# A change to a kernel

A Trainium2 kernel in raw Bass. Each change is traced through the code before it is run; then its result is given, and at the end why.

## The inputs

From the reference program:

~~~python
kernel_name = 'mk_conv_attn_hybrid_d4_conv_nchw512_r2_e3ce12'
~~~

The reference program's inputs, by name, type and shape:

~~~text
x: float32 [4, 256, 32, 32]
L0_conv_g_w: float32 [1, 256]
L0_conv_g_b: float32 [1]
L0_conv_theta_w: float32 [1, 256]
L0_conv_theta_b: float32 [1]
L0_conv_phi_w: float32 [1, 256]
L0_conv_phi_b: float32 [1]
L0_conv_w_w: float32 [256, 1]
L0_conv_w_b: float32 [256]
L0_conv_bn_gamma: float32 [256]
L0_conv_bn_beta: float32 [256]
L0_conv_bn_mean: float32 [256]
L0_conv_bn_var: float32 [256]
L0_conv_fc1_w: float32 [32, 256]
L0_conv_fc2_w: float32 [256, 32]
L1_conv_Wq: float32 [256, 256]
L1_conv_Wkv: float32 [512, 256]
L1_conv_Wo: float32 [256, 256]
L1_conv_bo: float32 [256]
L2_attn_ip_w: float32 [256, 256]
L2_attn_ip_b: float32 [256]
L2_attn_fw_ln_g: float32 [2, 256]
L2_attn_fw_ln_b: float32 [2, 256]
L2_attn_fw_slow_w: float32 [2, 776, 256]
L2_attn_fw_out_w: float32 [2, 256, 256]
L2_attn_ff_ln_g: float32 [256]
L2_attn_ff_ln_b: float32 [256]
L2_attn_ff_w1: float32 [1024, 256]
L2_attn_ff_b1: float32 [1024]
L2_attn_ff_w2: float32 [256, 1024]
L2_attn_ff_b2: float32 [256]
L2_ffn_input_patterns: float32 [1024, 256]
L2_ffn_process_input_weights: float32 [512, 1024]
L2_ffn_process_values: float32 [512, 128]
L2_ffn_output_input_weights: float32 [1024, 128]
L2_ffn_output_patterns: float32 [1024, 256]
L3_attn_w_qkv: float32 [256, 768]
L3_attn_conv_w: float32 [8, 8]
L3_attn_conv_b: float32 [8]
L3_attn_bn_gamma: float32 [8]
L3_attn_bn_beta: float32 [8]
L3_attn_w_out: float32 [256, 256]
L3_attn_b_out: float32 [256]
L3_ffn_w1: float32 [8, 256, 512]
L3_ffn_b1: float32 [8, 512]
L3_ffn_w2: float32 [8, 512, 256]
L3_ffn_b2: float32 [8, 256]
L3_ffn_wg: float32 [256, 8]
L3_ffn_bg: float32 [8]
~~~

## The kernel

This version passes the check below. Parts that the changes do not touch are left out, as marked.

~~~python
from contextlib import ExitStack
import concourse.bass as bass
from concourse import mybir
ALU = mybir.AluOpType
ACT = mybir.ActivationFunctionType
AX = mybir.AxisListType
F32 = mybir.dt.float32
P = 128
B, C, HW = 4, 256, 1024
T = B * HW
CH = C // P
GROUP = 512
NG = T // GROUP
TILE = 128
NT = T // TILE
HEADS, DH = 8, 32
EPS = 1e-5
VEC = {n: i for i, n in enumerate([
    "w_w", "w_b", "bn_gamma", "bn_beta", "bn_mean", "bn_var", "bo", "ip_b", "fw_g0", "fw_b0",
    "fw_g1", "fw_b1", "ff_g", "ff_b", "ff_b2", "b_out", "bn3_gamma", "bn3_beta", "conv_b"])}
CONST = {n: i for i, n in enumerate([
    "ident", "ones", "gn_avg", "mkron", "one", "small", "off"])}
class Steps:
    def __init__(self, eng, sem):
        self.eng, self.sem, self.n = eng, sem, 0
    def clear(self):
        self.eng.sem_clear(self.sem)
        self.n = 0
    def mark(self, ins):
        ins.then_inc(self.sem, 1)
        self.n += 1
    def sync(self):
        self.eng.wait_ge(self.sem, self.n)
    def done(self, ins):
        ins.then_inc(self.sem, 1)
        self.n += 1
        self.eng.wait_ge(self.sem, self.n)
# ... lines 38 to 42 left out
class Core:
    def __init__(self, nc, ctx, d):
        self.nc, self.ctx, self.d, self.sems = nc, ctx, d, []
        self.X = self.sb("X", [P, CH, T])
# ... lines 47 to 50 left out
        self.psum = ctx.enter_context(nc.psum_tensor("psum", [P, 8, 512], F32))
        self.bank = [self.psum[:, i, :] for i in range(8)]
    def sb(self, name, shape, ctx=None):
        return (ctx or self.ctx).enter_context(self.nc.sbuf_tensor(name, shape, F32))
    def sem(self, name):
        self.sems.append(self.nc.alloc_semaphore(name=name))
        return self.sems[-1]
    @staticmethod
    def credit(eng, sem, n):
        eng.sem_inc(sem, n)
    def end_stage(self):
        self.nc.clear_and_free_semaphores(self.sems)
        self.nc.all_engine_barrier()
        self.sems = []
    def const(self, name, lo=0, hi=P):
        return self.K[lo:hi, CONST[name], :]
    def load_table(self, act, func):
        act.activation(self.warm[:, self.warmed:self.warmed + 1], self.K[:, 0, 0:1], func)
        self.warmed += 1
    def vec(self, name, half):
        return self.V[:, VEC[name], half:half + 1]
@stage
def load_stage(k):
    nc, d = k.nc, k.d
    s = k.sem("s_loaded")
    with nc.Block() as block:
        @block.sync
        def _(sp):
            sp.dma_start(k.K[:, :, :], d["const"]).then_inc(s, 16)
            sp.dma_start(k.V[:, :, :], d["vec"]).then_inc(s, 16)
            for h in range(CH):
                sp.dma_start(k.X[:, h, :].rearrange("p (b n) -> p b n", b=B),
                             d["x"][:, P * h:P * h + P, :].rearrange("b p n -> p b n")).then_inc(s, 16)
            sp.wait_ge(s, 16 * (2 + CH))
@stage
def conv_stage(k):
    nc, d, X = k.nc, k.d, k.X
    W = 14
    R = 32
    with ExitStack() as ctx:
        sb = lambda n, s: k.sb(n, s, ctx)
        rep = sb("c_rep", [P, 3, CH, P])
        rep_b = sb("c_rep_b", [P, 3])
        fc1 = sb("c_fc1", [P, CH, R])
# ... lines 95 to 124 stand in the diff
        with nc.Block() as block:
            @block.sync
            def _(sp):
                sp.dma_start(rep[:, :, :, :], d["rep"]).then_inc(s_w, 16)
                sp.dma_start(rep_b[:, :], d["rep_b"]).then_inc(s_w, 16)
                sp.dma_start(fc1[:, :, :], d["fc1"]).then_inc(s_w, 16)
                sp.dma_start(fc2[:, :], d["fc2"]).then_inc(s_w, 16)
                sp.dma_start(wv[:, :, :], d["wv"]).then_inc(s_w, 16)
                sp.dma_start(wo[:, :, :], d["wo"]).then_inc(s_w, 16)
# ... lines 134 to 162 stand in the diff
                    for o in range(CH):
                        for n in range(2):
                            for h in range(CH):
                                mm = pe.matmul(bank[base + 2 * o + n][:, 0:2 * W * W],
                                               w[:, h, P * o:P * o + P],
                                               src[:, h, 2 * n:2 * n + 2, :].rearrange("p b w -> p (b w)"),
                                               start=(h == 0), stop=(h == CH - 1))
                            mm.then_inc(sig, 1)
            @block.scalar
            def _(act):
# ... lines 173 to 192 stand in the diff
                            act.wait_ge(ready, 2 * o + n + 1)
                            act.activation(dst[:, o, 2 * n:2 * n + 2, :].rearrange("p b w -> p (b w)"),
                                           bank[base + 2 * o + n][:, 0:2 * W * W], ACT.Copy).then_inc(sig, 1)
# ... lines 196 to 202 stand in the diff
                own.done(dve.reciprocal(inv[:, 0, :], inv[:, 1, :]))
                own.done(dve.tensor_tensor(inv[:, 1, :], inv[:, 0, :], vec("bn_gamma"), ALU.mult))
                own.done(dve.tensor_tensor(inv[:, 2, :], inv[:, 1, :], vec("w_w"), ALU.mult))
                own.done(dve.tensor_scalar(inv[:, 2, :], inv[:, 2, :], 1.0 / HW, None, ALU.mult))
                own.done(dve.tensor_tensor(inv[:, 3, :], vec("w_b"), vec("bn_mean"), ALU.subtract))
# ... lines 208 to 263 stand in the diff
                for b in range(B):
                    for h in range(CH):
                        xs = X[:, h, b * HW:(b + 1) * HW].rearrange("p (r w) -> p r w", r=32)
                        o = om[:, h, b, :].rearrange("p (r w) -> p r w", r=W).unsqueeze(3).broadcast_to([P, W, W, 2])
                        for r in range(2):
                            v = xs[:, 2 + r:30:2, 2:30].rearrange("p r (w c) -> p r w c", c=2)
                            last = dve.tensor_tensor(v, v, o, ALU.add)
                last.then_inc(s_dch, 1)
                dve.wait_ge(s_dch, own.n + 1)
@stage
def norm_stage(k, name, src, dst, gain=None, shift=None):
    nc = k.nc
    SET = NG // 2
    with ExitStack() as ctx:
        sq = k.sb(f"{name}_sq", [P, SET, CH, GROUP], ctx)
        std = k.sb(f"{name}_std", [P, 2, GROUP], ctx)
        rstd = k.sb(f"{name}_rstd", [P, 2, GROUP], ctx)
        eps = k.sb(f"{name}_eps", [P, 1], ctx)
        s_eps, s_mean, s_cen, s_sq, s_msq, s_std, s_rstd, s_bc, s_out, s_shift = (
            k.sem(f"s_{name}_{n}") for n in "eps mean cen sq msq std rstd bc out shift".split())
        bank = k.bank
        at = lambda ap, g: ap[:, :, GROUP * g:GROUP * g + GROUP]
        both = lambda ap: ap.unsqueeze(1).broadcast_to([P, CH, GROUP])
        quarter = lambda j: slice(32 * j, 32 * j + 32)
        wide = lambda g: bank[4 + g % SET]
        with nc.Block() as block:
            @block.gpsimd
            def _(pool):
                pool.memset(eps[:, :], EPS).then_inc(s_eps, 1)
            @block.tensor
            def _(pe):
                def mean(g):
                    if g >= 2:
                        pe.wait_ge(s_cen, g - 1)
                    for h in range(CH):
                        mm = pe.matmul(bank[g % 2], k.const("ones"), src[:, h, GROUP * g:GROUP * g + GROUP],
                                       start=(h == 0), stop=(h == CH - 1))
                    mm.then_inc(s_mean, 1)
                def squares(b):
                    pe.wait_ge(s_sq, SET * b + SET)
                    for h in range(CH):
                        for j in range(SET):
                            mm = pe.matmul(bank[2 + b][quarter(j), :], k.const("ones")[:, 0:32], sq[:, j, h, :],
                                           start=(h == 0), stop=(h == CH - 1))
                    mm.then_inc(s_msq, 1)
                def spread(b):
                    pe.wait_ge(s_rstd, b + 1)
                    for j in range(SET):
                        if b:
                            pe.wait_ge(s_out, j + 1)
                        pe.matmul(wide(j), k.const("ident")[quarter(j), 32 * j:32 * j + 1].broadcast_to([32, P]),
# ... lines 315 to 325 left out
            def _(act):
                k.load_table(act, ACT.Sqrt)
                act.wait_ge(s_eps, 1)
                def square(g):
                    act.wait_ge(s_cen, g + 1)
                    act.activation(sq[:, g % SET, :, :], at(dst, g), ACT.Square).then_inc(s_sq, 1)
                def root(b):
                    act.wait_ge(s_msq, b + 1)
                    act.activation(std[:, b, :], bank[2 + b], ACT.Sqrt, bias=eps[:, :]).then_inc(s_std, 1)
                def move(g):
                    if shift is not None:
                        act.wait_ge(s_out, g + 1)
                        for h in range(CH):
                            to = at(dst, g)[:, h, :]
                            act.activation(to, to, ACT.Identity, bias=k.vec(shift, h)).then_inc(s_shift, 1)
                for b in range(2):
                    for g in range(SET * b, SET * b + SET):
                        square(g)
                    root(b)
# ... lines 345 to 349 left out
            def _(dve):
                def centre(g):
                    dve.wait_ge(s_mean, g + 1)
                    dve.tensor_tensor(at(dst, g), at(src, g), both(bank[g % 2]), ALU.subtract).then_inc(s_cen, 1)
                def invert(b):
                    dve.wait_ge(s_std, b + 1)
                    dve.reciprocal(rstd[:, b, :], std[:, b, :]).then_inc(s_rstd, 1)
                def scale(g):
                    dve.wait_ge(s_bc, g + 1)
                    dve.wait_ge(s_cen, g + 1)
                    if gain is None:
                        dve.tensor_tensor(at(dst, g), at(dst, g), both(wide(g)), ALU.mult).then_inc(s_out, 1)
                    else:
                        for h in range(CH):
                            to = at(dst, g)[:, h, :]
                            last = dve.scalar_tensor_tensor(to, to, k.vec(gain, h), wide(g), ALU.mult, ALU.mult)
                        last.then_inc(s_out, 1)
# ... lines 367 to 371 left out
                for g in range(SET):
                    scale(g)
                invert(1)
                for g in range(SET, NG):
                    scale(g)
                dve.wait_ge(s_out, NG)
@stage
def dense_stage(k, name, w_dram, src, dst, bias=None, add=False):
    nc = k.nc
    with ExitStack() as ctx:
        w = k.sb(f"{name}_w", [P, CH, C], ctx)
        s_w, s_mm, s_out = (k.sem(f"s_{name}_{n}") for n in "w mm out".split())
        bank = k.bank
        with nc.Block() as block:
# ... lines 386 to 389 left out
            def _(pe):
                pe.wait_ge(s_w, 16)
                with pe.Fori(0, NG // 2) as i:
                    for u in range(2):
                        pe.wait_ge(s_out, i * 4 + 2 * u + 2)
                        for o in range(CH):
                            for h in range(CH):
                                mm = pe.matmul(bank[2 * u + o][:, :], w[:, h, P * o:P * o + P],
                                               src[:, h, bass.ds(i * 2 * GROUP + u * GROUP, GROUP)],
# ... lines 399 to 401 left out
            def _(dve):
                k.credit(dve, s_out, 4)
                with dve.Fori(0, NG // 2) as i:
                    for u in range(2):
                        for o in range(CH):
                            dve.wait_ge(s_mm, i * 4 + 2 * u + o + 1)
                            to = dst[:, o, bass.ds(i * 2 * GROUP + u * GROUP, GROUP)]
# ... lines 409 to 417 left out
def ffn_stage(k, H, Y):
    nc, d = k.nc, k.d
    FF = 1024
    FT = FF // P
    with ExitStack() as ctx:
# ... lines 423 to 425 left out
        hid = k.sb("ff_hid", [P, 2, FT, GROUP], ctx)
        s_w, s_up, s_relu, s_down, s_out = (k.sem(f"s_ff_{n}") for n in "w up relu down out".split())
        bank = k.bank
        with nc.Block() as block:
# ... lines 430 to 435 left out
            def _(pe):
                pe.wait_ge(s_w, 48)
                with pe.Fori(0, NG // 2) as i:
                    for u in range(2):
                        for f in range(FT):
                            if f >= 4:
                                pe.wait_ge(s_relu, i * 2 * FT + u * FT + f - 3)
                            for h in range(CH):
                                mm = pe.matmul(bank[f % 4][:, :], w1[:, h, P * f:P * f + P],
                                               H[:, h, bass.ds(i * 2 * GROUP + u * GROUP, GROUP)],
# ... lines 446 to 449 left out
                        for o in range(CH):
                            for f in range(FT):
                                mm = pe.matmul(bank[4 + 2 * u + o][:, :], w2[:, f, P * o:P * o + P],
                                               hid[:, u, f, :], start=(f == 0), stop=(f == FT - 1))
# ... lines 454 to 475 left out
def fast_weight_stage(k, layer, H):
# ... lines 477 to 480 left out
    with ExitStack() as ctx:
        sb = lambda n, s: k.sb(f"{n_}_{n}", s, ctx)
# ... lines 483 to 503 left out
        (s_w, s_staged, s_pj0, s_pj1, s_dif, s_exp, s_qk, s_tr, s_trc, s_ga, s_gb, s_bg, s_l8, s_qm, s_lo,
         s_t, s_l2, s_tt, s_z, s_nt, s_y, s_r0, s_ap, s_rk, s_pu, s_pt, s_ptc,
         s_o, s_ra, s_u, s_ui, s_m, s_fin, s_hold, s_okk, s_oq, s_om, s_late, s_zero, s_in, s_zx, s_go, s_dch) = (k.sem(f"s_{n_}_{n}") for n in names)
        bank, psum = k.bank, k.psum
# ... lines 508 to 525 left out
        with nc.Block() as block:
# ... lines 527 to 550 left out
            def _(pool):
                off = k.const("off")[:, 0:DH].unsqueeze(1).broadcast_to([P, HEADS, DH])
                def fetch(i):
                    pool.tensor_copy(stage[:, :, :].rearrange("p h (b n) -> p h b n", b=B), tokens(i)).then_inc(s_staged, 1)
# ... lines 555 to 574 left out
            def _(pe):
# ... lines 576 to 587 left out
                def gram(half, sig):
                    for g in range(2):
                        for c in range(4):
                            for jb in range(2):
                                j = 2 * half + jb
                                at = 96 * (2 * g + half)
# ... lines 594 to 612 left out
                def read_state():
                    for c in range(B):
                        for g in range(2):
                            for j in range(4):
                                at = 256 + P * g + 32 * c
# ... lines 618 to 621 left out
                def inside():
                    for g in range(2):
                        for j in range(4):
                            at, n = 256 + P * g, place(g, j)
                            pe.matmul(bank[6][rows(j), at:at + P], U[:, n, :], intra[:, n, :], start=False, stop=(g == 1))
                def through_state(half):
                    for g in range(2):
                        for c in range(B):
                            for jb in range(2):
                                j = 2 * half + jb
                                at = 32 * (2 * g + half)
# ... lines 633 to 636 left out
                def new_state(half):
                    for c in (2 * half, 2 * half + 1):
                        for g in range(2):
                            for j in range(4):
                                at = 64 * half + 32 * g
# ... lines 642 to 645 left out
                def body(i, new, inv, sol, rec):
# ... lines 647 to 650 left out
                    if sol:
# ... lines 652 to 655 left out
                        pe.sem_inc(s_go, 1)
                        solve(z3x, given, s_y)
                    if rec:
# ... lines 659 to 661 left out
                        pe.sem_inc(s_go, 1)
# ... lines 663 to 668 left out
                    if inv:
# ... lines 670 to 672 left out
                        pe.sem_inc(s_go, 1)
                        product(l8, l8t)
                    if sol:
                        pe.wait_ge(s_nt, s + 1)
                        pe.wait_ge(s_r0, s + 1)
                        pe.sem_inc(s_go, 1)
                        solve(ntx, first, s_ap)
                    if rec:
                        pe.wait_ge(s_ra, r * 2 + 1)
                        pe.sem_inc(s_go, 1)
# ... lines 683 to 687 left out
                    if inv:
                        pe.wait_ge(s_l2, v + 1)
                        pe.sem_inc(s_go, 1)
                        product(z1, l2)
                    if sol:
                        pe.wait_ge(s_rk, s * 2 + 1)
                        pe.sem_inc(s_go, 1)
                        solve(ntx, later, s_ap)
                    if rec:
                        pe.wait_ge(s_u, r + 1)
                        pe.wait_ge(s_late, r * 16 + 16)
                        pe.sem_inc(s_go, 1)
                        read_state()
                    if inv:
                        pe.wait_ge(s_z, v * 2 + 1)
                        pe.sem_inc(s_go, 1)
                        product(z2, l2)
                    if rec:
# ... lines 706 to 708 left out
                        pe.sem_inc(s_go, 1)
                        new_state(0)
                    if inv:
                        pe.wait_ge(s_tt, v + 1)
                        pe.sem_inc(s_go, 1)
                        product(tt, l2)
                    if rec:
                        pe.wait_ge(s_ui, r * 2 + 1)
                        pe.sem_inc(s_go, 1)
# ... lines 718 to 723 left out
                    if sol:
                        pe.wait_ge(s_rk, s * 2 + 2)
                        pe.sem_inc(s_go, 1)
                        solve(ntx, later, s_ap)
                    if inv:
                        pe.wait_ge(s_z, v * 2 + 2)
                        pe.wait_ge(s_lo, v + 1)
                        pe.sem_inc(s_go, 1)
                        product(z3, loff)
                    if new:
                        pe.wait_ge(s_trc, i + 1)
                        pe.sem_inc(s_go, 1)
# ... lines 736 to 739 left out
                    if new:
                        pe.wait_ge(s_ga, i + 1)
                        pe.sem_inc(s_go, 1)
# ... lines 743 to 746 left out
            def _(act):
                def spread(to, of, scale, sig, at=rows):
                    for c in range(4):
                        last = act.activation(to[rows(c), :, at(c)], of[rows(c), :, :], ACT.Copy, scale=scale)
                    last.then_inc(sig, 1)
                def body(i, new, inv, sol, rec):
# ... lines 753 to 763 left out
                    if new:
# ... lines 765 to 767 left out
                        act.activation(eb[:, 0, :], bank[1][:, C:C + HEADS], ACT.Exp, scale=-1.0).then_inc(s_exp, 1)
# ... lines 769 to 807 left out
            def _(dve):
# ... lines 809 to 814 left out
                def less_max(i):
                    dve.wait_ge(s_pj0, i + 1)
                    own.done(dve.tensor_reduce(mx[:, :], groups(bank[0][:, :]), AX.X, ALU.max))
                    dve.tensor_tensor(groups(dif[:, :]), groups(bank[0][:, :]), wide(mx[:, :], 16),
                                      ALU.subtract).then_inc(s_dif, 1)
                def sums(i):
                    dve.wait_ge(s_exp, i + 1)
# ... lines 822 to 837 left out
                def lower(i):
# ... lines 839 to 848 left out
                    dve.sem_inc(s_bg, 1)
                    own.mark(dve.tensor_tensor(l8[:, :, :], bg[:, :, :], small(1, HEADS), ALU.mult))
                    own.done(dve.tensor_tensor(z1[:, :, :], small(2, HEADS), l8t[:, :, :], ALU.subtract))
                    dve.sem_inc(s_l8, 1)
                def causal(i):
# ... lines 854 to 858 left out
                    dve.sem_inc(s_qm, 1)
                def corrected(r):
                    dve.wait_ge(s_ra, r * 2 + 2)
                    dve.tensor_tensor(U[:, :, :].rearrange("p (b m) e -> p b (m e)", b=2),
                                      pu[:, :, :].rearrange("p (b m) e -> p b (m e)", b=2),
                                      psum[:, 6:8, 0:128], ALU.subtract).then_inc(s_u, 1)
# ... lines 865 to 872 left out
                def solved(s):
# ... lines 874 to 883 left out
                    dve.sem_inc(s_pu, 1)
# ... lines 885 to 917 left out
def add_stage(k, name, dst, src):
    nc = k.nc
    s = k.sem(f"s_{name}_add")
# ... lines 921 to 940 left out
def pattern_stage(k, H, unsure):
# ... lines 942 to 954 left out
    with ExitStack() as ctx:
        sb = lambda n, s: k.sb(f"pt_{n}", s, ctx)
# ... lines 957 to 971 left out
        slope = sb("slope", [P, 2]); minus = sb("minus", [P, 2]); rest = sb("rest", [P, 2])
        off = sb("off", [P, 2]); half = sb("half", [P, 2]); gain = sb("gain", [P, 2]); shift = sb("shift", [P, 2])
        at = sb("at", [P, 2]); mine = sb("mine", [P, 2, 8]); best = sb("best", [P, 2, 8]); kth = sb("kth", [P, 2, 2])
# ... lines 975 to 977 left out
        (s_w, s_num, s_a, s_g, s_k, s_t, s_tc, s_ag, s_agc, s_y, s_yc, s_cnt, s_begun, s_trial, s_top, s_ex,
         s_dch, s_pch) = (k.sem(f"s_pt_{n}") for n in (
             "w num a g k t tc ag agc y yc cnt begun trial top ex dch pch").split())
        bank, psum = k.bank, k.psum
# ... lines 982 to 1004 left out
        with nc.Block() as block:
# ... lines 1006 to 1015 left out
            def _(pool):
# ... lines 1017 to 1026 left out
                def narrow(j, c):
# ... lines 1028 to 1045 left out
                    pool.tensor_tensor(tb[:, n, :, 0], ends[0], ends[1], ALU.subtract).then_inc(s_trial, 1)
# ... lines 1047 to 1136 left out
            def _(act):
                def gelu(s, u):
# ... lines 1139 to 1143 left out
                    act.activation(acts[:, lane(j), u, 0:LAYERS[layer(j)][0]], src, ACT.Gelu,
                                   accum_out=total[:, lane(j), u:u + 1]).then_inc(s_g, 1)
# ... lines 1146 to 1153 left out
                def count(s, at):
# ... lines 1155 to 1162 left out
                    for u in range(2):
                        if n_count[j, c] > 1:
                            act.wait_ge(s_cnt, 2 * n_count[j, c] - 3 + u)
                        act.activation(signs[:, u, 0:n], acts[:, lane(j), u, 0:n], ACT.Sign,
                                       bias=tb[:, lane(j), u, 0:1],
                                       accum_out=tb[:, lane(j), u, 1:2]).then_inc(s_cnt, 1)
# ... lines 1169 to 1223 left out
            def _(dve):
# ... lines 1225 to 1232 left out
                def close(j):
                    n, keep, counts = LAYERS[layer(j)]
                    a = lambda u: acts[:, lane(j), u, 0:n]
                    if layer(j) == PROC:
                        dve.wait_ge(s_g, n_act(j - 1, 1))
                        for u in range(2):
                            dve.tensor_reduce(top[:, u:u + 1], a(u), AX.X, ALU.max, negate=True).then_inc(s_top, 1)
# ... lines 1240 to 1290 left out
def unsure_stage(k, unsure, flag):
    nc = k.nc
    s_sum, s_flag = k.sem("s_us_sum"), k.sem("s_us_flag")
# ... lines 1294 to 1306 left out
def search_stage(k, H):
# ... lines 1308 to 1311 left out
    with ExitStack() as ctx:
        sb = lambda n, s: k.sb(f"ps_{n}", s, ctx)
# ... lines 1314 to 1324 left out
        (s_w, s_staged, s_a, s_g, s_k, s_t, s_tc, s_p, s_gp, s_top, s_ex, s_kp, s_tp, s_tpc, s_ag, s_agc,
         s_o, s_go, s_ko, s_to, s_toc, s_y, s_x, s_dch) = (k.sem(f"s_ps_{n}") for n in (
             "w staged a g k t tc p gp top ex kp tp tpc ag agc o go ko to toc y x dch").split())
        bank, psum = k.bank, k.psum
        with nc.Block() as block:
# ... lines 1330 to 1335 left out
            def _(pool):
                with pool.Fori(0, NT) as i:
                    pool.wait_ge(s_a, i + 1)
                    pool.tensor_copy(stage[:, :, :], H[:, :, bass.ds(i * TILE, TILE)]).then_inc(s_staged, 1)
# ... lines 1340 to 1386 left out
            def _(act):
                flat = lambda ap: ap.rearrange("p b n -> p (b n)")
                k.credit(act, s_go, 1)
                with act.Fori(0, NT) as i:
# ... lines 1391 to 1397 left out
                    act.activation(ex[:, :], acts[:, 0:N_PROC], ACT.Exp, bias=top[:, 0:1]).then_inc(s_ex, 1)
# ... lines 1399 to 1407 left out
            def _(dve):
                own = Steps(dve, s_dch)
                def take(n, count, first=None):
                    own.done(dve.memset(best[:, :], 0.0))
                    for r in range(count // 8):
                        src = (left if r else acts)[:, 0:n]
                        own.done(dve.max(best[:, :], src))
                        if r == 0 and first is not None:
                            first()
                        own.done(dve.match_replace(left[:, 0:n], best[:, :], src, TAKEN))
# ... lines 1418 to 1441 left out
def head_mixing_stage(k, H):
# ... lines 1443 to 1448 left out
    TI = NB * NQ
    SCALE = float(DH) ** -0.5
    with ExitStack() as ctx:
        sb = lambda n, s: k.sb(f"hm_{n}", s, ctx)
# ... lines 1453 to 1473 left out
        st = sb("st", [P, 8, CH]); toff = sb("toff", [P, CH, B])
        names = ("w kron hb q q_act q_dve k k_ev v v_ev vs vs_ev qd s nm ex rinv mix aq cp sq run t ac pv pv_ev "
                 "tot var sd dch pch").split()
        (s_w, s_kron, s_hb, s_q, s_q_act, s_q_dve, s_k, s_k_ev, s_v, s_v_ev, s_vs, s_vs_ev, s_qd, s_s, s_nm, s_ex, s_rinv,
         s_mix, s_aq, s_cp, s_sq, s_run, s_t, s_ac, s_pv, s_pv_ev, s_tot, s_var, s_sd, s_dch, s_pch) = (
             k.sem(f"s_hm_{n}") for n in names)
        bank, psum = k.bank, k.psum
        flat2 = lambda ap: ap.rearrange("p b n -> p (b n)")
        with nc.Block() as block:
# ... lines 1483 to 1492 left out
            def _(pool):
# ... lines 1494 to 1506 left out
                with pool.Fori(0, B) as b:
                    pool.wait_ge(s_v, b + 1)
                    pool.tensor_copy(hb[:, :, :], H[:, :, bass.ds(b * HW, HW)]).then_inc(s_hb, 1)
# ... lines 1510 to 1520 left out
            def _(pe):
# ... lines 1522 to 1625 left out
                pe.wait_ge(s_run, B * TI + 1)
# ... lines 1627 to 1632 left out
            def _(act):
                k.load_table(act, ACT.Exp)
                with act.Fori(0, B) as b:
                    def exponentials(i, u):
                        act.wait_ge(s_nm, b * TI + i + 1)
                        act.activation(ex[:, u, :], flat2(psum[:, 2 * u:2 * u + 2, :]), ACT.Exp,
                                       bias=nm[:, u:u + 1], accum_out=rsum[:, u:u + 1]).then_inc(s_ex, 1)
                    def squares(i, u):
                        act.wait_ge(s_cp, b * TI + i + 2)
                        act.activation(junk[:, :], Aq[:, u, :], ACT.Square,
                                       accum_out=ssq[:, bass.ds(b * TI + i, 1)]).then_inc(s_sq, 1)
# ... lines 1644 to 1650 left out
                    for pr in range(NPAIR):
                        act.wait_ge(s_q, b * 8 + 2 * pr + 2)
                        act.activation(q[:, pr, 512:HW], bank[2 * pr + 1], ACT.Copy, scale=SCALE).then_inc(s_q_act, 1)
# ... lines 1654 to 1678 left out
                act.activation(st[:, 4, :], st[:, 3, :], ACT.Sqrt).then_inc(s_sd, 1)
            @block.vector
            def _(dve):
# ... lines 1682 to 1687 left out
                with dve.Fori(0, B) as b:
                    def maxima(i, u):
                        dve.wait_ge(s_s, b * TI + i + 3)
                        dve.tensor_reduce(nm[:, u:u + 1], flat2(psum[:, 2 * u:2 * u + 2, :]),
                                          AX.X, ALU.max, negate=True).then_inc(s_nm, 1)
                    def inverse(i, u):
                        dve.wait_ge(s_ex, b * TI + i + 1)
                        dve.reciprocal(rinv[:, u:u + 1], rsum[:, u:u + 1]).then_inc(s_rinv, 1)
                    def running(i, u):
                        dve.wait_ge(s_cp, b * TI + i + 2)
                        dve.wait_ge(s_run, b * TI + i + 1)
                        dve.tensor_scalar(plus[:, :], Aq[:, u, :], cbcol[:, :], sums[:, :],
                                          ALU.add, ALU.add, accum_out=sums[:, :]).then_inc(s_run, 1)
# ... lines 1701 to 1744 left out
                dve.wait_ge(s_sq, B * TI)
                dve.tensor_reduce(ssum[:, :], ssq[:, :], AX.X, ALU.add).then_inc(s_dch, 1)
# ... lines 1747 to 1751 left out
                cb = k.V[:, VEC["conv_b"], :]
# ... lines 1753 to 1757 left out
                dve.tensor_scalar(st[:, 3, :], st[:, 2, :], EPS, None, ALU.add).then_inc(s_var, 1)
# ... lines 1759 to 1771 left out
def expert_stage(k, H):
    nc, d, X = k.nc, k.d, k.X
    E, F = 8, 512
    FT = F // P
# ... lines 1776 to 1778 left out
    S = NS * NH
# ... lines 1780 to 1782 left out
    with ExitStack() as ctx:
        sb = lambda n, s: k.sb(f"ex_{n}", s, ctx)
# ... lines 1785 to 1788 left out
        before = sb("before", [P, P])
# ... lines 1790 to 1798 left out
        at = ctx.enter_context(nc.sbuf_tensor("ex_at", [P, 2, NT], U32))
        gate = sb("gate", [P, 2, NT])
        m1 = sb("m1", [P, TPH]); gs = sb("gs", [P, TPH])
        xs = sb("xs", [P, 4, C]); xt = sb("xt", [P, 2, CH, P])
# ... lines 1803 to 1807 left out
        (s_w, s_wz, s_zero, s_zeroed, s_lg, s_sub, s_exp, s_mask, s_pre, s_place, s_tt, s_ttc, s_sent0, s_sent1, s_xt,
         s_xtc, s_up, s_h, s_turn, s_relu, s_down, s_y, s_half, s_acc, s_fold, s_out, s_dch) = (
             k.sem(f"s_ex_{n}") for n in names)
        s_sent = (s_sent0, s_sent1)
        s_x, s_st, s_got = ([k.sem(f"s_ex_{n}{r}") for r in range(4)] for n in ("x", "st", "got"))
        bank = k.bank
# ... lines 1814 to 1818 left out
        with nc.Block() as block:
            @block.sync
            def _(sp):
# ... lines 1822 to 1831 left out
                def load(hh, s, r):
                    sp.dma_start(xs[:, r, :], rows_in[hh][bass.ds(s * P, P), :]).then_inc(s_x[r], 16)
                def keep(hh, s, r):
                    sp.wait_ge(s_y, s + (2 + hh * NS))
                    sp.dma_start(rows_out[hh][bass.ds(s * P, P), :], ys[:, r, :]).then_inc(s_st[r], 16)
# ... lines 1837 to 1879 left out
            def _(pe):
# ... lines 1881 to 1895 left out
                def prefix(hh):
# ... lines 1897 to 1899 left out
                    pe.matmul(bank[6 + hh][:, P:2 * P], k.const("one"), m, start=True, stop=True).then_inc(s_pre, 1)
# ... lines 1901 to 1966 left out
            def _(act):
                for hh in range(NH):
                    act.wait_ge(s_sub, hh + 1)
                    act.activation(ge[:, TPH * hh:TPH * hh + TPH, :], cmp_[:, :, :], ACT.Exp).then_inc(s_exp, 1)
# ... lines 1971 to 1975 left out
                with act.Fori(0, S // 2) as j:
                    for u in range(2):
# ... lines 1978 to 1980 left out
                        for f in range(FT):
                            last = act.activation(ht[:, u, f, :], bank[4 + u][:, P * f:P * f + P], ACT.Relu,
# ... lines 1983 to 2204 left out
    for row, (n, keep, slope) in enumerate(((1024, 128, 2.884), (512, 64, 2.884), (1024, 128, 3.3))):
# ... lines 2206 to 2249 left out
~~~

## The check

Each version is built for the chip and then run in the instruction-level simulator with its race detector on. The run must end, and the outputs must be finite and agree with the reference within bounds. A version can fail by a data race, a semaphore race, a deadlock, NaN or inf, wrong values, a read of memory that it has not written, or a refusal by the build. The simulator fills memory that was never written with NaN and refuses most reads of bytes that still belong to an earlier tile.

## Change 1, to the kernel above

~~~diff
--- before.py
+++ after.py
@@ -95,30 +95,30 @@
         fc2 = sb("c_fc2", [R, C])
         wv = sb("c_wv", [P, CH, C])
         wo = sb("c_wo", [P, CH, C])
-        G = sb("c_G", [P, HW])
-        TH = sb("c_TH", [P, HW])
-        J = sb("c_J", [P, HW])
+        G = sb("c_G", [P, 2, HW])
+        TH = sb("c_TH", [P, 2, HW])
+        J = sb("c_J", [P, 512])
         inv = sb("c_inv", [P, 4, CH])
-        dot = sb("c_dot", [P, 4])
-        slope = sb("c_slope", [P, CH])
-        pooled = sb("c_pooled", [P, CH])
-        psum_x = sb("c_psum_x", [P, CH])
-        hid = sb("c_hid", [R, 1])
-        gate = sb("c_gate", [P, 3, CH])
-        st = sb("c_st", [P, CH, 2, 6])
-        mv = sb("c_mv", [P, CH, 2])
-        gs = sb("c_gs", [P, 2 * CH])
-        gr = sb("c_gr", [P, 2 * CH])
-        gv = sb("c_gv", [P, 6, CH])
-        ca = sb("c_ca", [P, 32, 15])
+        dot = sb("c_dot", [P, B, 4])
+        slope = sb("c_slope", [P, B, CH])
+        pooled = sb("c_pooled", [P, B, CH])
+        psum_x = sb("c_psum_x", [P, B, CH])
+        hid = sb("c_hid", [R, B])
+        gate = sb("c_gate", [P, B, 3, CH])
+        st = sb("c_st", [P, B, CH, 2, 6])
+        mv = sb("c_mv", [P, B, CH, 2])
+        gs = sb("c_gs", [P, B, 2 * CH])
+        gr = sb("c_gr", [P, B, 2 * CH])
+        gv = sb("c_gv", [P, B, 6, CH])
+        ca = sb("c_ca", [P, CH, 32, 15])
         cb = sb("c_cb", [P, 32, W])
         cc = sb("c_cc", [P, 15, W])
-        cd = sb("c_cd", [P, W, W])
+        cd = sb("c_cd", [P, CH, W, W])
         pg = sb("c_pg", [P, CH, B, W * W])
         vm = sb("c_vm", [P, CH, B, W * W])
         om = sb("c_om", [P, CH, B, W * W])
-        s_w, s_map, s_th, s_pool, s_fc1, s_hid, s_fc2, s_exp, s_gst, s_gavg, s_gvar, s_gsd, s_pg, s_img = (
-            k.sem("s_c_" + n) for n in "w map th pool fc1 hid fc2 exp gst gavg gvar gsd pg img".split())
+        s_w, s_map, s_th, s_pool, s_fc1, s_hid, s_fc2, s_exp, s_gst, s_gavg, s_gvar, s_gsd, s_pg, s_joint = (
+            k.sem("s_c_" + n) for n in "w map th pool fc1 hid fc2 exp gst gavg gvar gsd pg joint".split())
         s_var, s_std, s_vps, s_vm, s_ops, s_om, s_dch = (
             k.sem("s_c_" + n) for n in "var std vps vm ops om dch".split())
         bank = k.bank
@@ -134,29 +134,45 @@
             @block.tensor
             def _(pe):
                 pe.wait_ge(s_w, 96)
-                with pe.Fori(0, B) as b:
-                    pe.wait_ge(s_img, b + 1)
+                def maps(b):
+                    if b:
+                        pe.wait_ge(s_joint, b)
                     for n in range(2):
                         for q in range(3):
                             for h in range(CH):
                                 mm = pe.matmul(bank[3 * n + q][:, :], rep[:, q, h, :],
-                                               X[:, h, bass.ds(b * HW + n * 512, 512)],
+                                               X[:, h, b * HW + n * 512:b * HW + n * 512 + 512],
                                                start=(h == 0), stop=(h == CH - 1))
                     mm.then_inc(s_map, 1)
+                def squeeze(b):
                     pe.wait_ge(s_pool, b + 1)
+                    if b >= 2:
+                        pe.wait_ge(s_gvar, b - 1)
                     for h in range(CH):
-                        mm = pe.matmul(bank[6][0:R, 0:1], fc1[:, h, :], pooled[:, h:h + 1],
+                        mm = pe.matmul(bank[6][0:R, b:b + 1], fc1[:, h, :], pooled[:, b, h:h + 1],
                                        start=(h == 0), stop=(h == CH - 1))
                     mm.then_inc(s_fc1, 1)
                     pe.wait_ge(s_hid, b + 1)
                     for h in range(CH):
-                        mm = pe.matmul(bank[7][:, h:h + 1], fc2[:, P * h:P * h + P], hid[:, :],
+                        mm = pe.matmul(bank[7][:, CH * b + h:CH * b + h + 1], fc2[:, P * h:P * h + P], hid[:, b:b + 1],
                                        start=True, stop=True)
                     mm.then_inc(s_fc2, 1)
+                def average(b):
                     pe.wait_ge(s_gst, b + 1)
-                    pe.matmul(bank[6][:, 0:2 * CH], k.const("gn_avg"), gs[:, :],
+                    at = 16 + 2 * CH * b
+                    pe.matmul(bank[6][:, at:at + 2 * CH], k.const("gn_avg"), gs[:, b, :],
                               start=True, stop=True).then_inc(s_gavg, 1)
-                pe.wait_ge(s_img, B + 1)
+                maps(0)
+                maps(1)
+                squeeze(0)
+                for b in range(2, B):
+                    maps(b)
+                    squeeze(b - 1)
+                    average(b - 2)
+                squeeze(B - 1)
+                average(B - 2)
+                average(B - 1)
+                pe.wait_ge(s_pg, B)
                 for src, w, sig, base, ready in ((pg, wv, s_vps, 0, None), (vm, wo, s_ops, 4, s_vm)):
                     if ready is not None:
                         pe.wait_ge(ready, 4)
@@ -173,20 +189,34 @@
                 act.wait_ge(s_w, 96)
                 act.wait_ge(s_var, 1)
                 act.activation(inv[:, 1, :], inv[:, 0, :], ACT.Sqrt).then_inc(s_std, 1)
-                with act.Fori(0, B) as b:
+                def take(b):
                     act.wait_ge(s_map, b + 1)
+                    if b >= 2:
+                        act.wait_ge(s_pool, b - 1)
                     for n in range(2):
-                        act.activation(G[:, 512 * n:512 * n + 512], bank[3 * n + 2][:, :], ACT.Identity,
+                        act.activation(G[:, b % 2, 512 * n:512 * n + 512], bank[3 * n + 2][:, :], ACT.Identity,
                                        bias=rep_b[:, 2:3])
-                        last = act.activation(TH[:, 512 * n:512 * n + 512], bank[3 * n][:, :], ACT.Identity,
+                        last = act.activation(TH[:, b % 2, 512 * n:512 * n + 512], bank[3 * n][:, :], ACT.Identity,
                                               bias=rep_b[:, 0:1])
                     last.then_inc(s_th, 1)
+                def gates(b):
                     act.wait_ge(s_fc1, b + 1)
-                    act.activation(hid[:, :], bank[6][0:R, 0:1], ACT.Relu).then_inc(s_hid, 1)
+                    act.activation(hid[:, b:b + 1], bank[6][0:R, b:b + 1], ACT.Relu).then_inc(s_hid, 1)
                     act.wait_ge(s_fc2, b + 1)
-                    act.activation(gate[:, 0, :], bank[7][:, 0:CH], ACT.Exp, scale=-1.0).then_inc(s_exp, 1)
+                    act.activation(gate[:, b, 0, :], bank[7][:, CH * b:CH * b + CH], ACT.Exp, scale=-1.0).then_inc(s_exp, 1)
+                def root(b):
                     act.wait_ge(s_gvar, b + 1)
-                    act.activation(gv[:, 2, :], gv[:, 1, :], ACT.Sqrt).then_inc(s_gsd, 1)
+                    act.activation(gv[:, b, 2, :], gv[:, b, 1, :], ACT.Sqrt).then_inc(s_gsd, 1)
+                take(0)
+                take(1)
+                gates(0)
+                for b in range(2, B):
+                    take(b)
+                    gates(b - 1)
+                    root(b - 2)
+                gates(B - 1)
+                root(B - 2)
+                root(B - 1)
                 for sig, ready, dst, base in ((s_vm, s_vps, vm, 0), (s_om, s_ops, om, 4)):
                     for o in range(CH):
                         for n in range(2):
@@ -196,7 +226,6 @@
             @block.vector
             def _(dve):
                 own = Steps(dve, s_dch)
-                k.credit(dve, s_img, 1)
                 vec = lambda n: k.V[:, VEC[n], :]
                 dve.tensor_scalar(inv[:, 0, :], vec("bn_var"), EPS, None, ALU.add).then_inc(s_var, 1)
                 dve.wait_ge(s_std, 1)
@@ -208,56 +237,78 @@
                 own.done(dve.tensor_tensor(inv[:, 3, :], inv[:, 3, :], inv[:, 1, :], ALU.mult))
                 own.done(dve.tensor_tensor(inv[:, 3, :], inv[:, 3, :], vec("bn_beta"), ALU.add))
                 dve.wait_ge(s_w, 96)
-                with dve.Fori(0, B) as b:
-                    own.clear()
+                def joint(b):
                     dve.wait_ge(s_th, b + 1)
                     for n in range(2):
-                        own.done(dve.scalar_tensor_tensor(J[:, 0:512], bank[3 * n + 1][:, :], rep_b[:, 1:2],
-                                                          G[:, 512 * n:512 * n + 512], ALU.add, ALU.mult,
-                                                          accum_out=dot[:, n:n + 1]))
-                    own.done(dve.tensor_tensor(dot[:, 2:3], dot[:, 0:1], dot[:, 1:2], ALU.add))
-                    own.done(dve.tensor_scalar(slope[:, :], inv[:, 2, :], dot[:, 2:3], None, ALU.mult))
+                        own.done(dve.scalar_tensor_tensor(J[:, :], bank[3 * n + 1][:, :], rep_b[:, 1:2],
+                                                          G[:, b % 2, 512 * n:512 * n + 512], ALU.add, ALU.mult,
+                                                          accum_out=dot[:, b, n:n + 1]))
+                    dve.sem_inc(s_joint, 1)
+                    own.done(dve.tensor_tensor(dot[:, b, 2:3], dot[:, b, 0:1], dot[:, b, 1:2], ALU.add))
+                    own.done(dve.tensor_scalar(slope[:, b, :], inv[:, 2, :], dot[:, b, 2:3], None, ALU.mult))
                     for h in range(CH):
-                        xs = X[:, h, bass.ds(b * HW, HW)]
-                        own.done(dve.scalar_tensor_tensor(xs, TH[:, :], slope[:, h:h + 1], xs, ALU.mult, ALU.add,
-                                                          accum_out=psum_x[:, h:h + 1]))
-                    own.done(dve.tensor_scalar(pooled[:, :], psum_x[:, :], 1.0 / HW, None, ALU.mult))
-                    dve.tensor_tensor(pooled[:, :], pooled[:, :], inv[:, 3, :], ALU.add).then_inc(s_pool, 1)
+                        xs = X[:, h, b * HW:b * HW + HW]
+                        own.mark(dve.scalar_tensor_tensor(xs, TH[:, b % 2, :], slope[:, b, h:h + 1], xs, ALU.mult, ALU.add,
+                                                          accum_out=psum_x[:, b, h:h + 1]))
+                    own.sync()
+                    own.done(dve.tensor_scalar(pooled[:, b, :], psum_x[:, b, :], 1.0 / HW, None, ALU.mult))
+                    dve.tensor_tensor(pooled[:, b, :], pooled[:, b, :], inv[:, 3, :], ALU.add).then_inc(s_pool, 1)
+                def gated(b):
                     dve.wait_ge(s_exp, b + 1)
-                    own.done(dve.tensor_scalar(gate[:, 1, :], gate[:, 0, :], 1.0, None, ALU.add))
-                    own.done(dve.reciprocal(gate[:, 2, :], gate[:, 1, :]))
+                    own.done(dve.tensor_scalar(gate[:, b, 1, :], gate[:, b, 0, :], 1.0, None, ALU.add))
+                    own.done(dve.reciprocal(gate[:, b, 2, :], gate[:, b, 1, :]))
                     for h in range(CH):
-                        xs = X[:, h, bass.ds(b * HW, HW)]
-                        own.done(dve.tensor_scalar(xs, xs, inv[:, 3, h:h + 1], gate[:, 2, h:h + 1],
+                        xs = X[:, h, b * HW:b * HW + HW]
+                        own.mark(dve.tensor_scalar(xs, xs, inv[:, 3, h:h + 1], gate[:, b, 2, h:h + 1],
                                                    ALU.add, ALU.mult))
+                    own.sync()
                     for h in range(CH):
                         for n in range(2):
-                            own.done(dve.bn_stats(st[:, h, n, :], X[:, h, bass.ds(b * HW + 512 * n, 512)]))
-                        own.done(dve.bn_aggr(mv[:, h, :], st[:, h, :, :]))
-                    own.done(dve.tensor_copy(gs[:, 0:CH], mv[:, :, 0]))
-                    own.done(dve.tensor_tensor(gr[:, 0:CH], mv[:, :, 0], mv[:, :, 0], ALU.mult))
-                    dve.tensor_tensor(gs[:, CH:2 * CH], gr[:, 0:CH], mv[:, :, 1], ALU.add).then_inc(s_gst, 1)
+                            own.mark(dve.bn_stats(st[:, b, h, n, :], X[:, h, b * HW + 512 * n:b * HW + 512 * n + 512]))
+                    own.sync()
+                    for h in range(CH):
+                        own.mark(dve.bn_aggr(mv[:, b, h, :], st[:, b, h, :, :]))
+                    own.sync()
+                    own.mark(dve.tensor_copy(gs[:, b, 0:CH], mv[:, b, :, 0]))
+                    own.done(dve.tensor_tensor(gr[:, b, 0:CH], mv[:, b, :, 0], mv[:, b, :, 0], ALU.mult))
+                    dve.tensor_tensor(gs[:, b, CH:2 * CH], gr[:, b, 0:CH], mv[:, b, :, 1], ALU.add).then_inc(s_gst, 1)
+                def group(b):
+                    at = 16 + 2 * CH * b
                     dve.wait_ge(s_gavg, b + 1)
-                    own.done(dve.tensor_copy(gr[:, :], bank[6][:, 0:2 * CH]))
-                    own.done(dve.tensor_tensor(gv[:, 0, :], gr[:, 0:CH], gr[:, 0:CH], ALU.mult))
-                    own.done(dve.tensor_tensor(gv[:, 0, :], gr[:, CH:2 * CH], gv[:, 0, :], ALU.subtract))
-                    dve.tensor_scalar(gv[:, 1, :], gv[:, 0, :], EPS, None, ALU.add).then_inc(s_gvar, 1)
+                    own.done(dve.tensor_copy(gr[:, b, :], bank[6][:, at:at + 2 * CH]))
+                    own.done(dve.tensor_tensor(gv[:, b, 0, :], gr[:, b, 0:CH], gr[:, b, 0:CH], ALU.mult))
+                    own.done(dve.tensor_tensor(gv[:, b, 0, :], gr[:, b, CH:2 * CH], gv[:, b, 0, :], ALU.subtract))
+                    dve.tensor_scalar(gv[:, b, 1, :], gv[:, b, 0, :], EPS, None, ALU.add).then_inc(s_gvar, 1)
+                def pool(b):
+                    for h in range(CH):
+                        xs = X[:, h, b * HW:b * HW + HW].rearrange("p (r w) -> p r w", r=32)
+                        own.done(dve.tensor_tensor(ca[:, h, :, :], xs[:, :, 1:30:2], xs[:, :, 2:31:2], ALU.add))
+                        own.done(dve.tensor_tensor(cb[:, :, :], ca[:, h, :, 0:W], ca[:, h, :, 1:15], ALU.add))
+                        own.done(dve.tensor_tensor(cc[:, :, :], cb[:, 1:30:2, :], cb[:, 2:31:2, :], ALU.add))
+                        own.done(dve.tensor_tensor(cd[:, h, :, :], cc[:, 0:W, :], cc[:, 1:15, :], ALU.add))
                     dve.wait_ge(s_gsd, b + 1)
-                    own.done(dve.reciprocal(gv[:, 3, :], gv[:, 2, :]))
-                    own.done(dve.tensor_tensor(gv[:, 4, :], gr[:, 0:CH], gv[:, 3, :], ALU.mult))
-                    own.done(dve.tensor_scalar(gv[:, 5, :], gv[:, 4, :], -1.0, None, ALU.mult))
-                    own.done(dve.tensor_scalar(gv[:, 4, :], gv[:, 3, :], 1.0 / 16, None, ALU.mult))
+                    own.done(dve.reciprocal(gv[:, b, 3, :], gv[:, b, 2, :]))
+                    own.mark(dve.tensor_scalar(gv[:, b, 4, :], gv[:, b, 3, :], 1.0 / 16, None, ALU.mult))
+                    own.done(dve.tensor_tensor(gv[:, b, 0, :], gr[:, b, 0:CH], gv[:, b, 3, :], ALU.mult))
+                    own.done(dve.tensor_scalar(gv[:, b, 5, :], gv[:, b, 0, :], -1.0, None, ALU.mult))
                     for h in range(CH):
-                        xs = X[:, h, bass.ds(b * HW, HW)].rearrange("p (r w) -> p r w", r=32)
-                        own.done(dve.tensor_tensor(ca[:, :, :], xs[:, :, 1:30:2], xs[:, :, 2:31:2], ALU.add))
-                        own.done(dve.tensor_tensor(cb[:, :, :], ca[:, :, 0:W], ca[:, :, 1:15], ALU.add))
-                        own.done(dve.tensor_tensor(cc[:, :, :], cb[:, 1:30:2, :], cb[:, 2:31:2, :], ALU.add))
-                        own.done(dve.tensor_tensor(cd[:, :, :], cc[:, 0:W, :], cc[:, 1:15, :], ALU.add))
-                        own.done(dve.tensor_scalar(pg[:, h, bass.ds(b, 1), :].rearrange("p b w -> p (b w)"),
-                                                   cd[:, :, :].rearrange("p r w -> p (r w)"),
-                                                   gv[:, 4, h:h + 1], gv[:, 5, h:h + 1], ALU.mult, ALU.add))
-                    dve.nop().then_inc(s_img, 1)
-                own.clear()
+                        own.mark(dve.tensor_scalar(pg[:, h, b, :], cd[:, h, :, :].rearrange("p r w -> p (r w)"),
+                                                   gv[:, b, 4, h:h + 1], gv[:, b, 5, h:h + 1], ALU.mult, ALU.add))
+                    own.sync()
+                    dve.sem_inc(s_pg, 1)
+                joint(0)
+                joint(1)
+                gated(0)
+                for b in range(2, B):
+                    joint(b)
+                    group(b - 2)
+                    gated(b - 1)
+                    pool(b - 2)
+                group(B - 2)
+                gated(B - 1)
+                pool(B - 2)
+                group(B - 1)
+                pool(B - 1)
                 for h in range(CH):
                     own.done(dve.tensor_scalar(X[:, h, :], X[:, h, :], k.vec("bo", h), None, ALU.add))
                 dve.wait_ge(s_om, 4)
~~~

### Trace

1. Hunks in order.
- Allocations: `G`, `TH` get two slots and `J` shrinks to 512. `dot, slope, pooled, psum_x, hid, gate, st, mv, gs, gr, gv` get a batch index, and `ca`, `cd` an h index. `s_img` becomes `s_joint`.
- PE: the Fori becomes `maps`, `squeeze`, `average`. Banks 0-5 hold the maps, bank 6 columns b and 16+4b..19+4b, bank 7 columns 2b, 2b+1. The final wait is `s_pg` >= 4.
- ACT: `take`, `gates`, `root`, on `s_map, s_pool, s_fc1, s_fc2, s_gvar`.
- DVE credit on `s_img` is removed.
- DVE: `joint`, `gated`, `group`, `pool`. Both `own.clear()` calls are gone, some `done` become `mark` plus `sync`, and the pooling sums move ahead of the `s_gsd` wait.

2. Shapes and space. `G` and `TH` add 4096 bytes each per partition, `J` gives back 2048, `ca` adds 1920, `cd` 784, and the rest is a few hundred bytes. The growth is near 9 KiB in a stage whose printed buffers are each modest beside the 32 KiB `X`; no sum is needed. `gs[:, b, :]` is [P,4] against `at:at + 2 * CH`, 4 columns. `hid[:, b:b+1]` is [32,1], as before. `mv[:, b, :, 0]` is [P,2]. `st[:, b, h, :, :]` keeps [P,2,6]. `J[:, :]` matches 512 inputs. The last `average` column is 16+12+3 = 31, inside the bank. Each new operand starts on 4 bytes, and the DVE STT has one PSUM input, `bank[3*n+1]`.

3. Can `maps(b)` overwrite banks still being read? `maps(1)` waits `s_joint` >= 1. `dve.sem_inc(s_joint, 1)` follows two `own.done` STTs, so both reads of banks 1 and 4 are complete. `joint(0)` also waited `s_th` >= 1, set by ACT's last read of banks 0, 2, 3, 5. ScalarE is strict FIFO, so the last increment covers the earlier three. `maps(2)` needs 2 and `maps(3)` needs 3, one joint each. `sem_inc` runs on the sequencer, which would be unsafe behind an unfinished instruction, but the waits inside `done` precede it.

4. `X`. `maps(b)` reads batch b before `joint(b)` writes it: `s_map` b+1 goes to ACT, `s_th` b+1 to DVE. `maps(b+1)` may overlap DVE writes to batch b or b-1, but the columns differ by 1024. `gated(b)` writes after the `own.sync()` of `joint(b)`. The two marked h writes touch disjoint halves with separate accumulator columns.

5. `G`/`TH` slots. `take(2)` writes slot 0 after `s_pool` >= 1, which the end of `joint(0)` sends, after the sync over both TH reads. `take(3)` writes slot 1 after `s_pool` >= 2. `take(1)` uses an empty slot. `J` is reused only between `done` instructions.

6. Bank 6 has three users. The PE order is squeeze0, squeeze1, average0, squeeze2, average1, squeeze3, average2, average3.
- ACT reads column b before PE leaves `pe.wait_ge(s_hid, b + 1)`, so no later PE write meets that read.
- `group(0)` reads after average0, and squeeze2 waits `s_gvar` >= 1, sent after that copy was done.
- squeeze3 waits `s_gvar` >= 2, covering `group(1)`.
- average1 follows squeeze2, already past `group(0)`. average2 follows squeeze3, past `group(1)`.
- average3 has no `s_gvar` wait. Does it meet the `group(2)` read? It waits `s_gst` >= 4, from `gated(3)`, and the DVE tail runs `group(B - 2)` before `gated(B - 1)`. The copy in group 2 is `done`, so the read is finished.
- ACT against DVE: `gates(2)` reads after squeeze2, hence after `group(0)`; `gates(3)` after `group(1)`. `group(2)` needs average2, which follows `s_hid` 4.

7. Written bits in bank 6. The Trainium skill's PSUM page says a starting matmul clears the bits of the bank in its quadrants, not the data. In the batches only the pair of fc1 matmuls accumulates, and nothing starts between h=0 and h=1. Averages are single starting matmuls read before the next start, so no partial sum is lost.

8. Bank 7. squeeze1 writes columns 2, 3 while `exp` for batch 0 might still be reading columns 0, 1? `s_pool` 2 does not carry that exp. However, fc2 of squeeze1 waits `s_hid` >= 2, from the Relu in `gates(1)`, which sits behind `gates(0)` exp and `take(2)` on ACT. FIFO order makes the exp finished by then. Batches 2 and 3 repeat this.

9. Run for a cycle.
- PE maps0, ACT take0, DVE joint0 (`s_joint` 1, `s_pool` 1). PE maps1, ACT take1, PE squeeze0, ACT gates0, DVE joint1 then gated0 (`s_gst` 1).
- b=2: maps2 with `s_joint` 2, take2 with `s_map` 3, joint2. squeeze1 needs `s_hid` 2, which gates1 gives after take2. average0 gives `s_gavg` 1, then group0 gives `s_gvar` 1, root0 gives `s_gsd` 1, gated1 has `s_exp` 2, pool0 proceeds.
- b=3: maps3, take3, joint3. squeeze2 has `s_pool` 3 and `s_gvar` 1. average1, group1, gated2 (`s_exp` 3), pool1 via root1.
- Tail: squeeze3 with `s_gvar` 2, gates3, average2 with `s_gst` 3, group2, gated3, root2, pool2, average3 with `s_gst` 4, group3, root3, pool3. `s_pg` reaches 4. No wait points backwards.

10. `own` bookkeeping. Without clears, `s_dch` only grows: joint 7, gated 12, group 3, pool 14, so 36 per batch. `n` follows every mark and done, and the final `dve.wait_ge(s_dch, own.n + 1)` uses the same running count. Only DVE increments it. `s_joint` and `s_pg` likewise have one incrementer.

11. DVE hazards after marking. The `gs` copy is marked and the following `done` waits for both, so `s_gst` on the next instruction covers `gs[:, b, 0:CH]`. That last instruction reads `gr`, and `group(b)` overwrites `gr` only after `s_gavg`, which follows its `s_gst`. `bn_stats` are synced before `bn_aggr`, and those before `mv` is read. `gv[:, b, 0]` is rewritten in `pool` after `s_gsd`, behind the `s_gvar` instruction that read it. `gv` 4 is marked, but the two later `done` calls cover it before `pg`. `cb` and `cc` are reused behind `done`; `cd[:, h]` is separate per half. The `dve.sem_inc(s_pg, 1)` comes after a sync.

12. Values. gv5 = -(mean * rstd) now passes through row 0, gv4 = rstd/16, the same formula as before. `pool(b)` reads `X` after `gated(b)`, before the `bo` addition, also as before. The pooled, gate and hid indices agree between writer and reader for every b.

13. After the batches, PE writes banks 0-3 for `s_vps` and 4-7 for `s_ops`. `s_pg` 4 follows joint3, group3 and `s_exp` 4, so every earlier reader of the eight banks has finished.

14. Weighing: no fault was met. The riskiest accesses are average3 on bank 6, closed by `group(B - 2)` preceding `gated(B - 1)`, and the fc2 write against the earlier exp read, closed by `pe.wait_ge(s_hid, b + 1)` with ACT's FIFO. The forecast is a pass, with some doubt left for how the detector treats that implied ACT order.

Verdict before the run: it passes the check (chance of passing: 90 in 100).

### Result

The version passed the check. It also gave the right result on a Trainium2 chip.

## Why change 1 passed

A near version failed with a data race:

~~~text
PsumBankConflict: PSUM bank conflict (core 0): PE WRITE(psum) and the earlier DVE READ(psum) both use PSUM bank 6, partitions 0-31, and nothing orders them: the earlier instruction is DVE instruction #46 and engine PE is only synchronized with DVE instructions through #45.
Prior Instruction I-350 : DVE TensorCopy wait:S[s_c_gavg]>=1 out=[dt.float32@c_gr_set:[[16, 128], [1, 4]]] in=[dt.float32@psum_set+3088:[[4096, 128], [1, 4]]]  update:S[s_c_dch]++1
[cut]
~~~

From that version to this one:

~~~diff
--- before.py
+++ after.py
@@ -147,4 +147,6 @@
                 def squeeze(b):
                     pe.wait_ge(s_pool, b + 1)
+                    if b >= 2:
+                        pe.wait_ge(s_gvar, b - 1)
                     for h in range(CH):
                         mm = pe.matmul(bank[6][0:R, b:b + 1], fc1[:, h, :], pooled[:, b, h:h + 1],
~~~

PSUM bank 6 could most easily have broken. It holds the `fc1` results in column `b` and the averages from column 16, so PE and DVE share it. On PE, `squeeze(2)` follows `average(0)`. On DVE, `joint(2)` comes before `group(0)`, so `s_pool` >= 3 shows only that `joint(2)` has finished. It does not show that the copy in `group(0)` has read the bank. The added `pe.wait_ge(s_gvar, b - 1)` closes this: `s_gvar` 1 comes after that copy's `own.done`. For b=3 the value 2 covers `group(1)` in the same way.

The near version lacks only this wait. Its message names a DVE TensorCopy waiting `s_c_gavg` >= 1 at `psum_set+3088`. That is 6·512+16, the `group(0)` read. The PE write covers partitions 0-31, which fits the R=32 output of `squeeze(2)`; the message does not print that instruction, so this match is likely rather than shown.

The rule is that two engines may not touch one bank and quadrant unordered, even at different columns. The Trainium skill's PSUM page states it, and the message applies it to bank 6, partitions 0-31. `average(1)` sits behind `squeeze(2)`, and `average(3)` is held by `s_gst` >= 4. The chip run was right as well; the near version on a chip is not run.

The trace in hindsight. Step 6 decided it: "squeeze2 waits `s_gvar` >= 1, sent after that copy was done". Recounted: `own` takes 7+12+3+14 = 36 per batch, the last average column is 31, and the main growth is 8192-2048+1920+784 = 8848 bytes. Step 14 ranked `average(3)` and the `fc2` write as riskiest, while the near version broke at `squeeze(2)` against `group(0)`, which step 6 had closed. Step 2 skipped the space total and rested on a judgement of size; the build settles it. The pass settles the doubt about how the detector treats ACT's order behind `s_hid`.

To carry over. When a loop is software-pipelined and engines share a PSUM bank at different columns, check for each later write that its waits come after the other engine's last read of that bank, not merely after the data the write needs.
